# A change to a kernel

A Trainium2 kernel in raw Bass. Each change is traced through the code before it is run; then its result is given, and at the end why.

## The inputs

From the reference program:

~~~python
kernel_name = 'mk_prb_d1_jaxref_r4_a5c8c1'
~~~

The reference program's inputs, by name, type and shape:

~~~text
L0_attn_x: float32 [8, 1024, 256]
L0_attn_Wq: float32 [256, 1024]
L0_attn_bq: float32 [1024]
L0_attn_Wkv: float32 [256, 256]
L0_attn_bkv: float32 [256]
L0_attn_Wo: float32 [1024, 256]
L0_ffn_W_r: float32 [256, 256]
L0_ffn_W_k: float32 [256, 256]
L0_ffn_W_v: float32 [256, 256]
L0_ffn_mu_r: float32 [256]
L0_ffn_mu_k: float32 [256]
~~~

## The kernel

This version passes the check below. Parts that the changes do not touch are left out, as marked.

~~~python
import concourse.bass as bass
from concourse import mybir
from contextlib import ExitStack
B, T, E = 8, 1024, 256
H, D = 8, 128
P = 128
CT = E // P
CHUNK = 256
TPC = CHUNK // P
NC = T // CHUNK
NT = T // P
PAIRS = H // 2
SUB = P // H
STEPS = NT * H
SCALE = float(D) ** -0.5
EPS = 1e-5
MASKED = 1e30
HUGE = 3e38
# ... lines 19 to 28 stand in the diff
SHARED = NT // 2 * H
TURNS = (
    ((0, "FK", 0, 0),
     (1, "XT", 1, 0),
     (4, "Q", 1, 0),
     (6, "Q", 1, 1),
     (10, "FR", 0, 0),
     (10, "Q", 1, 2),
# ... lines 37 to 83 left out
def fillers():
    at = {it: [] for it in range(LAST_IT)}
    for r in range(NT):
        at[WO_AT[r]].append(("WO", r // TPC, r % TPC))
    for c in range(NC):
        for i, kind, ahead, p in TURNS[c]:
            at[c * PER + i].append((kind, c + ahead, p))
    return at
FILL = fillers()
# ... lines 93 to 104 stand in the diff
    for half in range(j, j + n):
        back = 1
        while not halves_of((s - back) % STEPS)[0] <= half < sum(halves_of((s - back) % STEPS)):
            back += 1
        if turned((s - back) % STEPS):
# ... lines 110 to 116 stand in the diff
for k, u in enumerate([u for it in range(SHARED) for u in FILL[it]]):
    G_BANK[u] = (k + 1) % 3
def turns():
    for it in range(LEAD):
        yield 0, it
    for b in range(B - 1):
        for it in range(LEAD, STEPS):
            yield b, it
        for it in range(LEAD):
            yield b, STEPS + it
            yield b + 1, it
    for it in range(LEAD, LAST_IT):
# ... lines 129 to 132 left out
def early(kind):
    return [1] if AT[kind][0] < 0 else []
def absent(b, c):
    return c == NC and b == B - 1
# ... lines 137 to 139 left out
def users_before():
    order = [(None, u) for u in START]
    for b, it in turns():
# ... lines 143 to 147 left out
    last, before = {}, {}
    for b, u in order:
        if u[0] == "S":
            bank = u[1] % 2 + 1
        elif u[0] == "T":
            bank = 3 + (T_FIRST[u[1]] + u[2]) % 2
        else:
            bank = G_BANK.get(u, 0)
        before[b, u] = last.get(bank)
        last[bank] = b, u
# ... lines 158 to 168 stand in the diff
    F, R = mybir.dt.float32, mybir.dt.float32r
    ALU, ACT = mybir.AluOpType, mybir.ActivationFunctionType
    x_v = x_d.rearrange("b (c t p) e -> (b c) p t e", t=TPC, p=P)
    out_v = out_d.rearrange("b (n p) e -> (b n) p e", p=P)
    with ExitStack() as ctx:
        def sb(name, shape, dt=F):
            return ctx.enter_context(nc.sbuf_tensor(name, shape, dt))
        def pb(name, shape):
            return ctx.enter_context(nc.psum_tensor(name, shape, F))
        def sem(name):
            return ctx.enter_context(nc.semaphore(name))
        xt = [sb(f"xt{i}", [P, CT, CHUNK], R) for i in range(2)]
# ... lines 181 to 187 stand in the diff
        wk = [sb(f"wk{i}", [P, CT, E], R) for i in range(2)]
        wkv = [sb(f"wkv{i}", [P, CT, 2 * D], R) for i in range(2)]
        wr = [sb(f"wr{i}", [P, CT, E], R) for i in range(2)]
        kh = [sb(f"kh{i}", [P, CT, CHUNK], R) for i in range(2)]
# ... lines 192 to 204 stand in the diff
        stats = sb("stats", [P, TPC, 6])
        mv = sb("mv", [P, TPC, 2])
        rstd = sb("rstd", [P, TPC])
# ... lines 208 to 210 left out
        qtmp = sb("qtmp", [P, QTMP, 2, CHUNK])
        mix = sb("mix", [P, CT, CHUNK])
        ka = sb("ka", [P, CT, CHUNK])
        gate = sb("gate", [P, TPC, E])
        xn = sb("xn", [P, TPC, E])
        X = sb("X", [P, 10, T // 2])
        bias = sb("bias", [P, 10])
# ... lines 218 to 225 stand in the diff
        pG = pb("pG", [P, 512])
        x_loaded = [sem(f"x_loaded{c}") for c in range(NC)]
        mu_loaded = sem("mu_loaded")
# ... lines 229 to 239 left out
        filled = {k: sem(f"filled_{k}") for k in ("XT", "KV", "KT", "Q", "FK", "FR", "FV", "WO")}
# ... lines 241 to 247 left out
        xt_ready = sem("xt_ready")
        kv_ready = sem("kv_ready")
        kt_hi = sem("kt_hi")
# ... lines 251 to 258 stand in the diff
        q_hi = sem("q_hi")
        q_ready = sem("q_ready")
        q_first = sem("q_first")
# ... lines 262 to 279 left out
        normed = sem("normed")
        turned_ready = sem("turned_ready")
        parked = [sem(f"parked{i}") for i in range(2)]
        landed = [sem(f"landed{i}") for i in range(4)]
        scaled = sem("scaled")
        turned_hi = sem("turned_hi")
        turned_lo = sem("turned_lo")
        t_filled = sem("t_filled")
        t_hi = sem("t_hi")
        t_lo = sem("t_lo")
        pv_done = sem("pv_done")
# ... lines 291 to 305 left out
        LATE = {2: ("wr", slice(0, CT)), 6: ("wv", slice(0, CT)),
                8: ("wo0", slice(0, 2)), 9: ("wo0", slice(2, 4)), 10: ("wo1", slice(0, 2)), 11: ("wo1", slice(2, 4))}
        def x_row(s, lo, hi):
            j, n = halves_of(s)
            return X[:, j:j + n, :].rearrange("p h n -> p (h n)")[:, lo:hi]
        def within_no(b, s):
# ... lines 312 to 319 stand in the diff
            k = G_BANK.get(u, 0)
            return pT[k - 3][:, :] if k > 2 else pS[k - 1][:, 1, :] if k else pG[:, :]
        block = ctx.enter_context(nc.Block())
        @block.sync
        def _(sp):
            sp.dma_start(xtok[:, 0, :, :], x_v[0, :, :, :]).then_inc(x_loaded[0], 16)
            def load(name, src):
                sp.dma_start(STAGE[name], src.rearrange("(t p) n -> p t n", p=P)).then_inc(w_loaded[name], 16)
# ... lines 328 to 330 left out
            sp.wait_ge(w_loaded["wq1"], 16)
            sp.dma_start(xtok[:, 1, :, :], x_v[1, :, :, :]).then_inc(x_loaded[1], 16)
            load("wr", wr_d)
            sp.dma_start(pet[:, CHUNK:T], pet_d[:, CHUNK:T]).then_inc(pet_loaded[1], 16)
            load("wv", wv_d)
            wo_v = wo_d.rearrange("(t p) n -> p t n", p=P)
            for i, name in enumerate(("wo0", "wo1")):
                sp.dma_start(STAGE[name], wo_v[:, i * H // 2:(i + 1) * H // 2, :]).then_inc(w_loaded[name], 16)
            for c in range(2, NC):
                sp.dma_start(xtok[:, c, :, :], x_v[c, :, :, :]).then_inc(x_loaded[c], 16)
            def store(b, c, t):
                sp.wait_ge(out_ready, b * NT + c * TPC + t + 1)
                sp.dma_start(out_v[b * NT + c * TPC + t, :, :], xtok[:, c, t, :]).then_inc(stored[c], 16)
            def reload(b, c):
# ... lines 345 to 382 stand in the diff
                    store(b, r // TPC, r % TPC)
                for r in [r for r in range(1, NT, TPC) if min(WO_AT[r] + 4, LAST_IT - 1) == it]:
                    if b < B - 1:
                        reload(b, r // TPC)
            for c in range(NC):
                sp.wait_ge(stored[c], 16 * TPC * B)
        @block.gpsimd
        def _(pool):
            nc.gpsimd.memset(ident[:, :], 0.0).then_inc(consts, 1)
            nc.gpsimd.memset(half[:, :], -0.5).then_inc(consts, 1)
            nc.gpsimd.memset(mask[:, :], 0.0).then_inc(consts, 1)
# ... lines 394 to 396 left out
            nc.gpsimd.memset(steps_of, MASKED).then_inc(tri_made, 1)
# ... lines 398 to 412 left out
            def split_xt(n):
                pool.wait_ge(xnt_ready, n + 1)
                nc.gpsimd.tensor_tensor(xt[1][:, :, :], xnt[:, :, 1:CHUNK + 1],
                                        xt[0][:, :, :].bitcast(F), ALU.subtract).then_inc(xt_ready, 1)
            def split_v(n, c):
                pool.wait_ge(v_hi, n + 1)
                tiles = slice(c * TPC, (c + 1) * TPC)
                nc.gpsimd.tensor_tensor(v[1][:, tiles, :], kv[:, 0, :].rearrange("p (t n) -> p t n", t=TPC), v[0][:, tiles, :].bitcast(F),
                                        ALU.subtract).then_inc(v_ready, 1)
            def split_q(n, slot, p, i, count=1):
                pool.wait_ge(q_hi, n * PAIRS + p + 1)
                h = 2 * p + i
# ... lines 425 to 454 stand in the diff
                if 0 <= s < STEPS:
                    w = width(s)
                    j = halves_of(s)[0]
                    pool.wait_ge(rec_ready, b * STEPS + s + 1)
                    pool.sem_inc(pool_passed, 1)
                    if packed(s):
                        own = (s % H + 1) * SUB
                        last = x_row(s, s // H * P, (s // H + 1) * P).rearrange("p (i n) -> p i n", i=4)
# ... lines 463 to 474 stand in the diff
                        continue
                    if kind == "XT":
                        split_xt(chunk_no(b, c))
                c, i = it // PER, it % PER
                if it < STEPS:
# ... lines 480 to 483 left out
                    if i == AT["ka_out"][c]:
                        pool.wait_ge(ka_hi, b * NC + c + 1)
                        nc.gpsimd.tensor_tensor(kh[1][:, :, :], ka[:, :, :], kh[0][:, :, :].bitcast(F),
                                                ALU.subtract).then_inc(ka_split, 1)
# ... lines 488 to 507 left out
        def _(act):
# ... lines 509 to 516 left out
            def xt_out(b, c):
# ... lines 518 to 524 left out
                if c % NC:
                    nc.scalar.copy(xnt[:, :, 0:1], xnt[:, :, CHUNK:CHUNK + 1]).then_inc(last_kept, 1)
                high = nc.scalar.copy(xt[0][:, :, :], g)
                if b is None:
                    high.then_inc(xt_first, 1)
# ... lines 530 to 533 left out
                nc.scalar.copy(xnt[:, :, 1:CHUNK + 1], g).then_inc(xnt_ready, 1)
            def kt_out(b, c):
                act.wait_ge(kv_ready, 2 * chunk_no(b, c) + 1)
                k0 = (c % NC) * CHUNK
                nc.scalar.activation(kt[0][:, k0:k0 + CHUNK], kv[:, 0, :], ACT.Copy, scale=-1.0
                                     ).then_inc(kt_hi, 1)
            def v_out(b, c):
                act.wait_ge(v_turned, chunk_no(b, c) + 1)
                if chunk_no(b, c) >= NC:
# ... lines 543 to 548 stand in the diff
                               qtmp[:, p % QTMP, :, :].rearrange("p i (t q) -> p i t q", q=SUB)).then_inc(q_hi, 1)
            def mix_before(n, which):
                if which or n:
                    act.wait_ge(mix_split, 2 * n + which)
                for t in range(CT):
                    m = (1 - which) * CT + t
                    nc.scalar.activation(mix[:, t, :], xnt[:, t, 0:CHUNK], ACT.Copy,
                                         scale=omu[:, m:m + 1]).then_inc(prev_ready, 1)
            def mix_out(n, which):
                if which:
                    act.wait_ge(filled["FK"], n + 1)
                elif n:
                    act.wait_ge(filled["FR"], n)
# ... lines 562 to 582 stand in the diff
                        mix_before(chunk_no(b, c), 1)
                    if i == AT["mixr_out"][c]:
                        mix_out(chunk_no(b, c), 1)
                    if i == AT["ka_out"][c]:
                        act.wait_ge(square_ready, b * NC + c + 1)
                        nc.scalar.copy(kh[0][:, :, :], ka[:, :, :]).then_inc(ka_hi, 1)
                    if i == AT["mixk_prev"][c] and not absent(b, c + 1):
                        act.wait_ge(xnt_ready, chunk_no(b, c + 1) + 1)
# ... lines 591 to 595 left out
                elif it == STEPS + 8 and not absent(b, NC):
                    act.wait_ge(pv_done, (b + 1) * (STEPS // 2))
# ... lines 598 to 634 left out
                if 0 <= first < STEPS and first % 2 == 0:
                    pair = first // 2
# ... lines 637 to 643 left out
                if 0 <= s < STEPS:
# ... lines 645 to 647 left out
                    nc.scalar.activation(x_row(s, 0, w), x_row(s, 0, w), ACT.Exp, bias=bias[:, j:j + 1],
                                         scale=-1.0, accum_out=total[:, j:j + 1]).then_inc(exp_done, 1)
# ... lines 650 to 668 left out
        def _(dve):
            def norm_stats(n):
                slot = n % NC
# ... lines 672 to 682 left out
            def norm_apply(n):
# ... lines 684 to 686 left out
                for t in range(TPC):
                    nc.vector.scalar_tensor_tensor(xn[:, t, :], xtok[:, n % NC, t, :], mv[:, t, 0:1],
                                                   rstd[:, t:t + 1].broadcast_to((P, E)),
                                                   ALU.subtract, ALU.mult).then_inc(xn_ready, 1)
            def kv_out(b, c):
                n = chunk_no(b, c)
                dve.wait_ge(filled["KV"], chunk_no(b, c) + 1)
                g = g_bank("KV", c, 0)
                t0 = (c % NC) * CHUNK
                if n == 1:
# ... lines 697 to 702 stand in the diff
                nc.vector.tensor_scalar(kv[:, 1, :], g[:, CHUNK:2 * CHUNK], bkv[:, 1:2], 0.0, ALU.add, ALU.add
                                        ).then_inc(kv_ready, 1)
            def kt_out(b, c):
                dve.wait_ge(kt_hi, chunk_no(b, c) + 1)
                k0 = (c % NC) * CHUNK
                nc.vector.scalar_tensor_tensor(kt[1][:, k0:k0 + CHUNK], kv[:, 0, :], -1.0,
                                               kt[0][:, k0:k0 + CHUNK].bitcast(F), ALU.mult, ALU.subtract
                                               ).then_inc(kt_ready, 1)
                dve.wait_ge(filled["KT"], chunk_no(b, c) + 1)
                dve.wait_ge(kt_ready, chunk_no(b, c) + 1)
                nc.vector.tensor_copy(kv[:, 0, :], g_bank("KT", c, 0)[:, 0:CHUNK]).then_inc(v_turned, 1)
            def q_out(b, c, p):
                n = chunk_no(b, c)
                dve.wait_ge(filled["Q"], chunk_no(b, c) * PAIRS + p + 1)
                if n * PAIRS + p >= QTMP:
                    dve.wait_ge(q_ready, 2 * (n * PAIRS + p - QTMP + 1))
                    dve.wait_ge(q_first, min(n * PAIRS + p - QTMP + 1, PAIRS))
# ... lines 720 to 722 left out
                for i in range(2):
                    h = 2 * p + i
                    nc.vector.scalar_tensor_tensor(qtmp[:, p % QTMP, i, :],
                                                   g_bank("Q", c, p)[:, i * CHUNK:(i + 1) * CHUNK], bq[:, h:h + 1],
                                                   pet[:, t0:t0 + CHUNK], ALU.add, ALU.add).then_inc(q_sum, 1)
            def token_mix(n, which):
                n = 2 * n + which
                x_now = xnt[:, :, 1:CHUNK + 1]
                dve.wait_ge(prev_ready, n * CT + CT)
                for t in range(CT):
                    m = (1 - which) * CT + t
# ... lines 734 to 739 stand in the diff
                dve.wait_ge(w_hi[name], done)
                nc.vector.tensor_tensor(W[name][1][:, tiles, :], STAGE[name][:, tiles, :],
                                        W[name][0][:, tiles, :].bitcast(F), ALU.subtract).then_inc(w_lo[name], 1)
            def split_first(p):
                dve.wait_ge(q_hi, p + 1)
                nc.vector.tensor_tensor(qt[1][:, 0, :, 2 * p, :],
                                        qtmp[:, p % QTMP, 0, :].rearrange("p (t q) -> p t q", q=SUB),
                                        qt[0][:, 0, :, 2 * p, :].bitcast(F), ALU.subtract).then_inc(q_first, 1)
# ... lines 748 to 750 left out
            nc.vector.tensor_reduce(mask[:, T - SUB:T], steps_of.rearrange("p h c -> p c h"),
                                    mybir.AxisListType.X, ALU.max).then_inc(tri_ready, 1)
            dve.wait_ge(xt_first, 1)
            nc.vector.tensor_tensor(xt[1][:, :, :], g_bank("XT", 0, 0).rearrange("p (t n) -> p t n", t=CT),
                                    xt[0][:, :, :].bitcast(F), ALU.subtract).then_inc(xt_ready, 1)
# ... lines 756 to 776 left out
            def turn(b, it):
                s = it - 2
                if 0 <= s < STEPS:
                    j = halves_of(s)[0]
                    dve.wait_ge(exp_done, b * STEPS + s + 1)
                    nc.vector.reciprocal(rec[:, j:j + 1], total[:, j:j + 1]).then_inc(rec_ready, 1)
                s = it - V_LAG
                if s in TURNED:
                    nk = s // H + 1
                    k = turned_no(b, s)
                    dve.wait_ge(normed, b * N_BODY + N_FIRST[s + 1])
                    if scaled_by_act(s):
                        dve.wait_ge(scaled, b * C_FIRST[STEPS] + C_FIRST[s + 1])
                    if k >= 2:
                        dve.wait_ge(parked[k % 2], 16 * (k // 2))
                    nc.vector.transpose(Y[:, k % 2, :, 0:nk, :].rearrange("p a k c -> p k a c"),
# ... lines 793 to 818 stand in the diff
                    n = chunk_no(b, c)
                    if kind == "XT":
                        if c == NC:
# ... lines 822 to 828 left out
                    elif kind == "FV":
                        dve.wait_ge(tanh_ready, n + 1)
                        dve.wait_ge(filled["FV"], n + 1)
                        nc.vector.scalar_tensor_tensor(gate[:, :, :], gate[:, :, :], 1.0,
                                                       g_bank(kind, c, p).rearrange("p (t n) -> p t n", t=TPC),
                                                       ALU.add, ALU.mult).then_inc(gated_ready, 1)
                        dve.wait_ge(gated_ready, n + 1)
                        nc.vector.scalar_tensor_tensor(xtok[:, c, :, :], gate[:, :, :], 0.5, xtok[:, c, :, :],
                                                       ALU.mult, ALU.add).then_inc(mixed, 1)
# ... lines 838 to 854 left out
                if 0 <= first < STEPS and first % 2 == 0:
                    pair = first // 2
# ... lines 857 to 882 left out
            for b, it in turns():
                turn(b, it)
                if b == 0 and it in LATE:
                    name, tiles = LATE[it]
                    weight_lo(name, tiles, len([x for i, x in LATE.items() if i <= it and x[0] == name]))
        @block.tensor
        def _(pe):
            PASSES = ((0, 0), (0, 1), (1, 0))
            def product(out, terms, start=True, stop=True):
                n = len(terms) * len(PASSES)
                k = 0
                for a, m in terms:
                    for i, j in PASSES:
                        last = nc.tensor.matmul(out, a[i], m[j], start=start and k == 0, stop=stop and k == n - 1)
# ... lines 897 to 925 left out
            def fill(b, u):
# ... lines 927 to 931 left out
                if kind == "XT":
                    pe.wait_ge(xn_ready, n * TPC + TPC)
                    for ct in range(CT):
                        for t in range(TPC):
                            o = ct * CHUNK + t * P
                            last = nc.tensor.transpose(out[:, o:o + P], xn[:, t, ct * P:(ct + 1) * P], ident[:, :])
                elif kind == "KV":
                    pe.wait_ge(xt_ready, n + 1)
                    for i in range(2):
                        last = product(out[:, i * CHUNK:(i + 1) * CHUNK],
                                       [([w[:, ct, i * D:(i + 1) * D] for w in wkv],
                                         [x[:, ct, :] for x in xt]) for ct in range(CT)])
                elif kind == "KT":
                    pe.wait_ge(kv_ready, 2 * n + 2)
                    for t in range(TPC):
                        last = nc.tensor.transpose(out[:, t * P:(t + 1) * P], kv[:, 1, t * P:(t + 1) * P], ident[:, :])
                elif kind == "Q":
                    pe.wait_ge(xt_ready, n + 1)
                    for i in range(2):
                        h = 2 * p + i
                        last = product(out[:, i * CHUNK:(i + 1) * CHUNK],
                                       [([w[:, ct, h * D:(h + 1) * D] for w in wq],
                                         [x[:, ct, :] for x in xt]) for ct in range(CT)])
                elif kind == "FK":
                    pe.wait_ge(mix_split, (b * NC + c) * 2 + 1)
                    for j in range(CT):
                        last = product(out[:, j * CHUNK:(j + 1) * CHUNK],
                                       [([w[:, ct, j * P:(j + 1) * P] for w in wk],
                                         [m[:, ct, :] for m in mh]) for ct in range(CT)])
                elif kind == "FR":
                    pe.wait_ge(mix_split, (b * NC + c) * 2 + 2)
                    for t in range(TPC):
                        last = product(out[:, t * E:(t + 1) * E],
                                       [([m[:, ct, t * P:(t + 1) * P] for m in mh],
                                         [w[:, ct, :] for w in wr]) for ct in range(CT)])
                elif kind == "FV":
                    pe.wait_ge(ka_split, b * NC + c + 1)
                    for t in range(TPC):
                        last = product(out[:, t * E:(t + 1) * E],
                                       [([m[:, ct, t * P:(t + 1) * P] for m in kh],
                                         [w[:, ct, :] for w in wv]) for ct in range(CT)])
                elif kind == "WO":
                    pe.wait_ge(o_hi, (b * NT + c * TPC + p + 1) * PAIRS)
                    for i, j in PASSES:
                        if i:
                            pe.wait_ge(o_lo, (b * NT + c * TPC + p + 1) * PAIRS)
                        for h in range(H):
                            last = nc.tensor.matmul(out[:, 0:E], ot[i][:, h, :], wo[j][:, h, :],
                                                    start=(i, j, h) == (0, 0, 0), stop=i == 1 and h == H - 1)
                last.then_inc(filled[kind], 1)
            def turn(b, it):
                first_row = b == 0
                s = it - T_LAG
                if 0 <= s < STEPS and not turned(s):
                    pe.wait_ge(normed, b * N_BODY + N_FIRST[s + 1])
                    if scaled_by_act(s):
                        pe.wait_ge(scaled, b * C_FIRST[STEPS] + C_FIRST[s + 1])
                    for m, (k, nk) in enumerate(t_banks(s)):
                        u = T_FIRST[s] + m
                        if BEFORE[b, ("T", s, m)]:
                            wait_emptied(*BEFORE[b, ("T", s, m)])
                        for i in range(nk):
                            last = nc.tensor.transpose(pT[u % 2][:, i * P:(i + 1) * P],
                                                       x_row(s, (k + i) * P, (k + i + 1) * P), ident[:, :])
                        last.then_inc(t_filled, 1)
# ... lines 997 to 999 left out
                for u in FILL[it]:
                    if u[0] != "WO" and u != ("KT", NC, 0) and not absent(b, u[1]):
                        fill(b, u)
                part = it - PV_LAG
                if 0 <= part < STEPS:
# ... lines 1005 to 1040 stand in the diff
                    qi = s // H
                    c = qi // TPC
                    w = width(s)
                    n = chunk_no(b, c)
                    if s % PER == 0:
                        pe.wait_ge(kt_ready, n + 1)
                        pe.wait_ge(q_ready, n * H + H)
                        if first_row and s == 0:
                            pe.wait_ge(q_first, PAIRS)
# ... lines 1050 to 1055 left out
                    for a in range(halves):
                        last = product(pS[s % 2][:, a, 0:wn],
# ... lines 1058 to 1095 left out
def kernel(L0_attn_x, L0_attn_Wq, L0_attn_bq, L0_attn_Wkv, L0_attn_bkv, L0_attn_Wo, L0_ffn_W_r, L0_ffn_W_k,
# ... lines 1097 to 1101 left out
    arrays = {
# ... lines 1103 to 1109 left out
        "bq": np.asarray(L0_attn_bq).reshape(H, D).T,
        "bkv": np.asarray(L0_attn_bkv).reshape(2, D).T,
        "mu": np.concatenate([np.asarray(L0_ffn_mu_r).reshape(CT, P), np.asarray(L0_ffn_mu_k).reshape(CT, P)]).T,
        "pet": pe.T,
    }
    arrays = {name: np.ascontiguousarray(a) for name, a in arrays.items()}
    nc = bacc.Bacc("TRN2", target_bir_lowering=False, num_devices=1, dynamic_dma_scratch_size=1024)
# ... lines 1117 to 1123 stand in the diff
~~~

## The check

Each version is built for the chip and then run in the instruction-level simulator with its race detector on. The run must end, and the outputs must be finite and agree with the reference within bounds. A version can fail by a data race, a semaphore race, a deadlock, NaN or inf, wrong values, a read of memory that it has not written, or a refusal by the build. The simulator fills memory that was never written with NaN and refuses most reads of bytes that still belong to an earlier tile.

## Change 1, to the kernel above

~~~diff
--- before.py
+++ after.py
@@ -19,10 +19,16 @@
 T_LAG = 6
 PV_LAG = 8
 V_LAG = 3
-H_LAG = (7, 7)
-L_LAG = (7, 8)
+F_LAG = (4, 4, 4, 4, 4, 4, 4, 4)
+H_LAG = (7, 7, 7, 7, 7, 7, 7, 7)
+L_LAG = ((7, 8), (7, 8), (7, 8), (7, 8), (7, 8), (7, 8), (7, 8), (7, 8))
+MODE = ("0000", "0000", "1111", "1111", "1111", "1111", "1111", "1111")
+SCALED = ()
+EARLY = (0, 0, 0, 0, 0, 0, 0, 0)
 C_LAG = 2
-QTMP = 4
+QTMP = 3
+ADDED = 4
+ADD_ROW = 4
 LEAD = 11
 PER = TPC * H
 LAST_IT = STEPS + LEAD
@@ -93,12 +99,18 @@
 START = [("XT", 0, 0), ("KV", 0, 0), ("Q", 0, 0), ("KT", 0, 0)] + [("Q", 0, p) for p in range(1, PAIRS)]
 def halves_of(s):
     return HALVES[s], 1 if s < SHARED else 2
+def turns_of(s):
+    return int(MODE[s // H][s % H // 2])
 def turned(s):
-    return s >= 16 and s % 2 == 0
+    return s % 2 < turns_of(s)
 def packed(s):
     return s >= H and s % H < 2
+def sign(s):
+    return -1.0 if turned(s) else 1.0
+def summed_by_dma(s):
+    return turned(s) and not packed(s) and s // H >= ADD_ROW
 def zeroed(s):
-    return P - (s % H + 1) * SUB
+    return (s + 1) % 2 * SUB
 def turned_before(s):
     j, n = halves_of(s)
     found = []
@@ -110,7 +122,7 @@
             found.append((TURNED.index((s - back) % STEPS), s < back))
     return found
 def scaled_by_act(s):
-    return not packed(s) and (s > 999)
+    return s in SCALED and not packed(s)
 def width(s):
     return s // H * P + (s % H + 1) * SUB
 G_BANK = dict(zip(START, (0, 1, 2, 3, 4, 0, 2)))
@@ -158,11 +170,13 @@
     return before
 T_FIRST = [sum(len(t_banks(r)) for r in range(s)) for s in range(STEPS + 1)]
 T_BODY = T_FIRST[STEPS]
-N_FIRST = [sum((SUB * 2 if packed(r) else P) > (r % H + 1) * SUB for r in range(s))
-           + sum((not scaled_by_act(r)) + packed(r) for r in range(s)) for s in range(STEPS + 1)]
+N_FIRST = [sum((r + 1) % 2 + (not scaled_by_act(r)) + packed(r) for r in range(s)) for s in range(STEPS + 1)]
 N_BODY = N_FIRST[STEPS]
 TURNED = [s for s in range(STEPS) if turned(s)]
-WITHIN = [s for s in TURNED if packed(s)]
+SUMMED = [s for s in TURNED if summed_by_dma(s)]
+OTHERS = [s for s in TURNED if not summed_by_dma(s)]
+FETCHED = [s for s in range(0, STEPS, 2) if turned(s)]
+WITHIN = [s for s in FETCHED if packed(s)]
 C_FIRST = [sum(1 for r in range(s) if scaled_by_act(r)) for s in range(STEPS + 1)]
 BEFORE = users_before()
 def build(nc, x_d, wq_d, wkv_d, wo_d, wr_d, wk_d, wv_d, bq_d, bkv_d, mu_d, pet_d, out_d, park_d):
@@ -181,7 +195,7 @@
         mh = [sb(f"mh{i}", [P, CT, CHUNK], R) for i in range(2)]
         wv = [sb(f"wv{i}", [P, CT, E], R) for i in range(2)]
         kt = [sb(f"kt{i}", [P, T], R) for i in range(2)]
-        pt = [sb(f"pt{i}", [P, 2, NT, 2 * P], R) for i in range(2)]
+        pt = [sb(f"pt{i}", [P, 2 + i, 2 * NT * P], R) for i in range(2)]
         wo = [sb(f"wo{i}", [P, H, E], R) for i in range(2)]
         gap = sb("gap", [P, 16])
         wq = [sb(f"wq{i}", [P, CT, H * D], R) for i in range(2)]
@@ -192,13 +206,14 @@
         qt = [sb(f"qt{i}", [P, 2, CHUNK // SUB, H, SUB], R) for i in range(2)]
         v = [sb(f"v{i}", [P, NT, D], R) for i in range(2)]
         vs = sb("vs", [P, TPC, D], R)
+        vn = sb("vn", [P, NT, D], R)
         ot = [sb(f"ot{i}", [P, H, P], R) for i in range(2)]
         bq = sb("bq", [P, H])
         mu = sb("mu", [P, 4])
         omu = sb("omu", [P, 4])
         bkv = sb("bkv", [P, 2])
         pet = sb("pet", [P, T])
-        mask = sb("mask", [P, T])
+        mask = sb("mask", [P, T], mybir.dt.bfloat16)
         ident = sb("ident", [P, P])
         xtok = sb("xtok", [P, NC, TPC, E])
         kv = sb("kv", [P, 2, CHUNK])
@@ -218,8 +233,7 @@
         total = sb("total", [P, 10])
         rec = sb("rec", [P, 10])
         Y = sb("Y", [P, 2, 4, NT, 32])
-        Z = sb("Z", [P, 2, 4, NT, 32])
-        steps_of = Z[:, 0, 0, 0:4, :].rearrange("p k c -> p (k c)").rearrange("p (h c) -> p h c", h=H)
+        steps_of = X[:, 9, 0:P].rearrange("p (h c) -> p h c", h=H)
         pS = [pb(f"pS{i}", [P, 2, 512]) for i in range(2)]
         pT = [pb(f"pT{i}", [P, 512]) for i in range(2)]
         pO = pb("pO", [P, 512])
@@ -251,8 +265,11 @@
         kt_ready = sem("kt_ready")
         v_turned = sem("v_turned")
         v_hi = sem("v_hi")
+        v_neg = sem("v_neg")
+        added = [sem(f"added{i}") for i in range(ADDED)]
         v_ready = sem("v_ready")
         vs_zero = sem("vs_zero")
+        x_zero = sem("x_zero")
         vs_loaded = sem("vs_loaded")
         within_lo = sem("within_lo")
         q_sum = sem("q_sum")
@@ -312,8 +329,17 @@
             return b * len(WITHIN) + WITHIN.index(s)
         def turned_no(b, s):
             return b * len(TURNED) + TURNED.index(s)
-        def pt_of(i, s):
-            return pt[i][:, s // 2 % 2, :, s % 2 * P:(s % 2 + 1) * P]
+        def fetched_no(b, s):
+            return b * len(FETCHED) + FETCHED.index(s - s % 2)
+        def added_no(b, s):
+            return b * len(SUMMED) + SUMMED.index(s)
+        def lo_no(b, s):
+            return b * len(OTHERS) + OTHERS.index(s)
+        def pair_no(b, s):
+            return b * (STEPS // 2) + s // 2
+        def pt_of(i, b, s):
+            nk = s // H + 1
+            return pt[i][:, pair_no(b, s) % (2 + i), 0:2 * nk * P].rearrange("p (t a k c) -> p t a k c", t=2, a=4, c=32)
         def chunk_no(b, c):
             return 0 if b is None else b * NC + c
         def g_bank(*u):
@@ -345,38 +371,42 @@
                 sp.wait_ge(stored[c], (b + 1) * (16 * TPC))
                 sp.dma_start(xtok[:, c, :, :], x_v[b * NC + NC + c, :, :, :]).then_inc(x_loaded[c], 16)
             def park(b, s):
-                k, nk = turned_no(b, s), s // H + 1
+                k, m, nk = turned_no(b, s), fetched_no(b, s), s // H + 1
+                t = s % 2
                 sp.wait_ge(turned_ready, k + 1)
-                if k >= 4:
-                    sp.wait_ge(landed[k % 4], 64 * (k // 4))
-                sp.dma_start(park_d[k % 4, :, :, 0:nk * 32],
+                if m >= 4:
+                    sp.wait_ge(landed[m % 4], 64 * (m // 4))
+                sp.dma_start(park_d[m % 4, t, :, :, 0:nk * 32],
                              Y[:, k % 2, :, 0:nk, :].rearrange("p a k c -> p a (k c)")).then_inc(parked[k % 2], 16)
             def fetch(b, s):
-                k, nk = turned_no(b, s), s // H + 1
-                sp.wait_ge(parked[k % 2], 16 * (k // 2 + 1))
-                if k >= 2:
-                    sp.wait_ge(turned_lo, k - 1)
-                    done = (k - 2) // len(TURNED), TURNED[(k - 2) % len(TURNED)]
-                    if done[1] in WITHIN:
-                        sp.wait_ge(within_lo, within_no(*done) + 1)
+                g, m, nk = pair_no(b, s), fetched_no(b, s), s // H + 1
+                tiles = turns_of(s)
+                for t in range(tiles):
+                    k = turned_no(b, s + t)
+                    sp.wait_ge(parked[k % 2], 16 * (k // 2 + 1))
+                if g >= 3:
+                    sp.wait_ge(pv_done, g - 2)
                 for q in range(4):
-                    sp.dma_start(Z[32 * q:32 * (q + 1), k % 2, :, 0:nk, :].rearrange("r a k c -> r a (k c)"),
-                                 park_d[k % 4, :, q, 0:nk * 32].rearrange("(a r) n -> r a n", a=4)
-                                 ).then_inc(landed[k % 4], 16)
+                    rows = pt[1][32 * q:32 * (q + 1), g % 3, 0:tiles * nk * P].bitcast(F)
+                    sp.dma_start(rows.rearrange("r (x n) -> r x n", n=nk * 32),
+                                 park_d[m % 4, 0:tiles, :, q, 0:nk * 32].rearrange("t (a r) n -> r (t a) n", a=4)
+                                 ).then_inc(landed[m % 4], 16)
             def stack(b, c):
                 n = b * NC + c
                 sp.wait_ge(v_ready, n + 1)
                 if n:
                     sp.wait_ge(pv_done, (n * TPC - 1) * PAIRS + 1)
                 tiles = slice(c * TPC, (c + 1) * TPC)
-                for q, i in enumerate((0, 0, 1)):
-                    sp.dma_start(vs[32 * q:32 * (q + 1), :, :].bitcast(F), v[i][0:32, tiles, :].bitcast(F)
+                sp.wait_ge(v_neg, n + 1)
+                for q, part in enumerate((v[0], vn, v[1])):
+                    sp.dma_start(vs[32 * q:32 * (q + 1), :, :].bitcast(F), part[0:32, tiles, :].bitcast(F)
                                  ).then_inc(vs_loaded, 16)
             for b, it in turns():
                 if it < STEPS and it % PER == (2 if it >= PER else 11):
                     stack(b, it // PER)
-                if it - V_LAG - 1 in TURNED:
-                    fetch(b, it - V_LAG - 1)
+                for s in FETCHED:
+                    if s + F_LAG[s // H] == it:
+                        fetch(b, s)
                 if it - V_LAG in TURNED:
                     park(b, it - V_LAG)
                 for r in [r for r in range(NT) if min(WO_AT[r] + 1, LAST_IT - 1) == it]:
@@ -425,30 +455,31 @@
                 nc.gpsimd.tensor_tensor(qt[1][:, slot, :, h, :],
                                         qtmp[:, p % QTMP, i, :].rearrange("p (t q) -> p t q", q=SUB),
                                         qt[0][:, slot, :, h, :].bitcast(F), ALU.subtract).then_inc(q_ready, count)
+            def split_both(n, slot, p):
+                pool.wait_ge(q_hi, n * PAIRS + p + 1)
+                nc.gpsimd.tensor_tensor(qt[1][:, slot, :, 2 * p:2 * p + 2, :].rearrange("p t i q -> p i t q"),
+                                        qtmp[:, p % QTMP, :, :].rearrange("p i (t q) -> p i t q", q=SUB),
+                                        qt[0][:, slot, :, 2 * p:2 * p + 2, :].bitcast(F).rearrange("p t i q -> p i t q"),
+                                        ALU.subtract).then_inc(q_ready, 2)
             def split_mix(n, which):
                 pool.wait_ge(mix_hi, 2 * n + which + 1)
                 nc.gpsimd.tensor_tensor(mh[1][:, :, :], mix[:, :, :], mh[0][:, :, :].bitcast(F),
                                         ALU.subtract).then_inc(mix_split, 1)
             def turn(b, it):
-                for s in [s for s in TURNED if s + L_LAG[s % 2] == it]:
-                    nk = s // H + 1
-                    k = turned_no(b, s)
-                    pool.wait_ge(turned_hi, k + 1)
-                    whole = nk - packed(s)
-                    nc.gpsimd.tensor_tensor(pt_of(1, s)[:, 0:whole, :].rearrange("p k (a c) -> p a k c", a=4),
-                                            Z[:, k % 2, :, 0:whole, :],
-                                            pt_of(0, s)[:, 0:whole, :].rearrange("p k (a c) -> p a k c", a=4).bitcast(F),
-                                            ALU.subtract).then_inc(turned_lo, 1)
-                for kind, c, p in FILL[it - 2] if it > 1 else []:
-                    if absent(b, c):
-                        continue
-                    if kind == "Q":
-                        split_q(chunk_no(b, c), c % 2, p, 1)
+                for s in [s for s in TURNED if s - s % 2 + L_LAG[s // H][s % 2] == it]:
+                    whole = s // H + 1 - packed(s)
+                    pool.wait_ge(turned_hi, fetched_no(b, s) + 1)
+                    low, high = [pt_of(i, b, s)[:, s % 2, :, 0:whole, :].rearrange("p a k c -> p a (k c)") for i in (1, 0)]
+                    if summed_by_dma(s):
+                        k = added_no(b, s)
+                        pool.dma_start(low.bitcast(F), high.bitcast(F), accum_op=ALU.add).then_inc(added[k % ADDED], 16)
+                    else:
+                        nc.gpsimd.tensor_tensor(low, low.bitcast(F), high.bitcast(F), ALU.add).then_inc(turned_lo, 1)
                 for kind, c, p in FILL[it - 1] if it else []:
                     if absent(b, c):
                         continue
                     if kind == "Q":
-                        split_q(chunk_no(b, c), c % 2, p, 0)
+                        split_both(chunk_no(b, c), c % 2, p)
                     elif kind == "KT" and c < NC:
                         split_v(chunk_no(b, c), c)
                 s = it - 2
@@ -463,12 +494,12 @@
                         if own < 2 * SUB:
                             nc.gpsimd.memset(last[:, :, own:2 * SUB], 0.0).then_inc(normed, 1)
                         nc.gpsimd.tensor_scalar(last[:, 1:4, 0:own], last[:, 0:1, 0:own].broadcast_to((P, 3, own)),
-                                                rec[:, j:j + 1], 1.0, ALU.mult, ALU.mult).then_inc(normed, 1)
+                                                rec[:, j:j + 1], sign(s), ALU.mult, ALU.mult).then_inc(normed, 1)
                         pool.wait_ge(normed, b * N_BODY + N_FIRST[s + 1] - 1)
                     elif zeroed(s):
                         nc.gpsimd.memset(x_row(s, w, w + zeroed(s)), 0.0).then_inc(normed, 1)
                     if not scaled_by_act(s):
-                        nc.gpsimd.tensor_scalar(x_row(s, 0, w), x_row(s, 0, w), rec[:, j:j + 1], 1.0,
+                        nc.gpsimd.tensor_scalar(x_row(s, 0, w), x_row(s, 0, w), rec[:, j:j + 1], sign(s),
                                                 ALU.mult, ALU.mult).then_inc(normed, 1)
                 for kind, c, p in FILL[it]:
                     if absent(b, c):
@@ -543,6 +574,8 @@
                     act.wait_ge(vs_loaded, 48 * (chunk_no(b, c) - NC + 1))
                 tiles = slice((c % NC) * TPC, (c % NC + 1) * TPC)
                 nc.scalar.copy(v[0][:, tiles, :], kv[:, 0, :].rearrange("p (t n) -> p t n", t=TPC)).then_inc(v_hi, 1)
+                nc.scalar.activation(vn[:, tiles, :], kv[:, 0, :].rearrange("p (t n) -> p t n", t=TPC), ACT.Copy,
+                                     scale=-1.0).then_inc(v_neg, 1)
             def q_out(b, c, p):
                 act.wait_ge(q_sum, (chunk_no(b, c) * PAIRS + p) * 2 + 2)
                 nc.scalar.copy(qt[0][:, c % 2, :, 2 * p:2 * p + 2, :].rearrange("p t i q -> p i t q"),
@@ -562,21 +595,22 @@
                 act.wait_ge(mix_ready, (2 * n + which + 1) * CT)
                 nc.scalar.copy(mh[0][:, :, :], mix[:, :, :]).then_inc(mix_hi, 1)
             def turn(b, it):
-                for s in [s for s in TURNED if s + H_LAG[s % 2] == it]:
-                    nk = s // H + 1
-                    k = turned_no(b, s)
+                for s in [s for s in FETCHED if s + H_LAG[s // H] == it]:
+                    m = fetched_no(b, s)
                     if b or s // 2 > 1:
-                        act.wait_ge(pv_done, b * (STEPS // 2) + s // 2 - 1)
-                    act.wait_ge(landed[k % 4], 64 * (k // 4 + 1))
-                    nc.scalar.copy(pt_of(0, s)[:, 0:nk, :].rearrange("p k (a c) -> p a k c", a=4),
-                                   Z[:, k % 2, :, 0:nk, :]).then_inc(turned_hi, 1)
+                        act.wait_ge(pv_done, pair_no(b, s) - 1)
+                    act.wait_ge(landed[m % 4], 64 * (m // 4 + 1))
+                    high, raw = [pt_of(i, b, s)[:, 0:turns_of(s), :, :, :].rearrange("p t a k c -> p (t a k c)")
+                                 for i in (0, 1)]
+                    nc.scalar.activation(high, raw.bitcast(F), ACT.Copy, scale=-1.0).then_inc(turned_hi, 1)
                 s = it - T_LAG
                 if 0 <= s < STEPS:
                     for m, (k, nk) in enumerate(t_banks(s)):
                         u = T_FIRST[s] + m
                         act.wait_ge(t_filled, b * T_BODY + u + 1)
-                        nc.scalar.copy(pt_of(0, s)[:, k:k + nk, :],
-                                       pT[u % 2][:, 0:nk * P].rearrange("p (k n) -> p k n", n=P)).then_inc(t_hi, 1)
+                        nc.scalar.copy(pt_of(0, b, s)[:, s % 2, :, k:k + nk, :].rearrange("p a k c -> p k a c"),
+                                       pT[u % 2][:, 0:nk * P].rearrange("p (k a c) -> p k a c", a=4, c=32)
+                                       ).then_inc(t_hi, 1)
                 c, i = it // PER, it % PER
                 if it < STEPS:
                     if i == AT["mixr_prev"][c]:
@@ -697,6 +731,7 @@
                     dve.wait_ge(pet_loaded[1], 16)
                 if not (b is None):
                     dve.wait_ge(v_ready, n)
+                    dve.wait_ge(v_neg, n)
                     dve.wait_ge(filled["KT"], n)
                 nc.vector.scalar_tensor_tensor(kv[:, 0, :], g[:, 0:CHUNK], bkv[:, 0:1], pet[:, t0:t0 + CHUNK],
                                                ALU.add, ALU.add).then_inc(kv_ready, 1)
@@ -734,6 +769,8 @@
                     nc.vector.scalar_tensor_tensor(mix[:, t, :], x_now[:, t, :], mu[:, m:m + 1], mix[:, t, :],
                                                    ALU.mult, ALU.add).then_inc(mix_ready, 1)
             nc.vector.memset(vs[96:P, :, :].bitcast(F), 0.0).then_inc(vs_zero, 1)
+            nc.vector.memset(X[:, 6:9, 0:E], 0.0).then_inc(x_zero, 1)
+            nc.vector.memset(X[:, 9, P:E], 0.0).then_inc(x_zero, 1)
             norm_stats(0)
             nc.vector.memset(xnt[:, :, 0:1], 0.0).then_inc(xnt_zero, 1)
             def weight_lo(name, tiles, done=1):
@@ -793,26 +830,26 @@
                                         x_row(s, 0, nk * P).rearrange("p (k a c) -> p k a c", a=4, c=32)
                                         ).then_inc(turned_ready, 1)
                 s = it - T_LAG
-                for w in [w for w in WITHIN if w + H_LAG[w % 2] + 1 == it]:
-                    last = w // H
-                    dve.wait_ge(turned_hi, turned_no(b, w) + 1)
-                    within = pt_of(0, w)[32:64, last, :].rearrange("p (a c) -> p a c", a=4)
-                    nc.vector.tensor_tensor(within, Z[32:64, turned_no(b, w) % 2, :, last, :], within.bitcast(F),
-                                            ALU.subtract).then_inc(within_lo, 1)
+                for w in [w for w in WITHIN if w + H_LAG[w // H] + 1 == it]:
+                    dve.wait_ge(turned_hi, fetched_no(b, w) + 1)
+                    within, raw = [pt_of(i, b, w)[32:64, 0:turns_of(w), :, w // H, :] for i in (0, 1)]
+                    nc.vector.tensor_tensor(within, raw.bitcast(F), within.bitcast(F), ALU.add).then_inc(within_lo, 1)
                 if 0 <= s < STEPS:
                     for m, (k, nk) in enumerate(t_banks(s)):
                         u = T_FIRST[s] + m
                         dve.wait_ge(t_hi, b * T_BODY + u + 1)
+                        high, low = [pt_of(i, b, s)[:, s % 2, :, :, :].rearrange("p a k c -> p k a c") for i in range(2)]
                         whole = nk - (packed(s) and k + nk == s // H + 1)
                         if whole:
-                            low = nc.vector.tensor_tensor(pt_of(1, s)[:, k:k + whole, :],
-                                                          pT[u % 2][:, 0:whole * P].rearrange("p (k n) -> p k n", n=P),
-                                                          pt_of(0, s)[:, k:k + whole, :].bitcast(F), ALU.subtract)
+                            last = nc.vector.tensor_tensor(low[:, k:k + whole, :, :], high[:, k:k + whole, :, :].bitcast(F),
+                                                           pT[u % 2][:, 0:whole * P].rearrange("p (k a c) -> p k a c", a=4, c=32),
+                                                           ALU.subtract)
                         if whole < nk:
-                            within = pt_of(0, s)[32:64, s // H, :]
-                            low = nc.vector.tensor_tensor(within, pT[u % 2][32:64, whole * P:nk * P], within.bitcast(F),
-                                                          ALU.subtract)
-                        low.then_inc(t_lo, 1)
+                            within = high[32:64, s // H, :, :]
+                            last = nc.vector.tensor_tensor(within, within.bitcast(F),
+                                                           pT[u % 2][32:64, whole * P:nk * P].rearrange("p (a c) -> p a c", a=4),
+                                                           ALU.subtract)
+                        last.then_inc(t_lo, 1)
                 for kind, c, p in FILL[it]:
                     if absent(b, c):
                         continue
@@ -1005,36 +1042,43 @@
                     pair = part // 2
                     nk = part // H + 1
                     plain = nk - packed(2 * pair)
+                    summed = pO[:, 0:2 * P].rearrange("p (t a c) -> p t a c", t=2, a=4)
                     work = [(k, i, j) for i, j in ((0, 0), (1, 0), (0, 1)) for k in range(plain)]
-                    early = len(work) // 2 if nk > 8 else 0
+                    early = EARLY[nk - 1] * plain
                     for n in range(early, len(work)) if part % 2 else range(early):
                         k, i, j = work[n]
                         if n == 0:
                             if pair % (PER // 2) == 0:
                                 pe.wait_ge(v_ready, b * NC + part // PER + 1)
+                                pe.wait_ge(v_neg, b * NC + part // PER + 1)
                             if pair or not first_row:
                                 pe.wait_ge(o_lo, b * (STEPS // 2) + pair)
+                            if turned(2 * pair):
+                                pe.wait_ge(turned_hi, fetched_no(b, part) + 1)
                             for s in (2 * pair + 1, 2 * pair):
-                                if turned(s):
-                                    pe.wait_ge(turned_hi, turned_no(b, s) + 1)
-                                else:
+                                if not turned(s):
                                     pe.wait_ge(t_hi, b * T_BODY + T_FIRST[s + 1])
                         if n == 2 * plain:
                             for s in (2 * pair + 1, 2 * pair):
                                 if turned(s):
-                                    pe.wait_ge(turned_lo, turned_no(b, s) + 1)
+                                    if summed_by_dma(s):
+                                        pe.wait_ge(added[added_no(b, s) % ADDED], 16 * (added_no(b, s) // ADDED + 1))
+                                    else:
+                                        pe.wait_ge(turned_lo, lo_no(b, s) + 1)
                                 else:
                                     pe.wait_ge(t_lo, b * T_BODY + T_FIRST[s + 1])
-                        last = nc.tensor.matmul(pO[:, 0:2 * P], v[i][:, k, :], pt[j][:, pair % 2, k, :],
+                        own = (part % H // 2 + 1) * 2 * SUB if k == nk - 1 else P
+                        last = nc.tensor.matmul(summed, (vn if j else v[i])[0:own, k, :],
+                                                pt_of(j, b, part)[0:own, :, :, k, :],
                                                 start=n == 0, stop=n == 3 * nk - 1)
                     if part % 2:
                         if packed(2 * pair):
                             pe.wait_ge(vs_loaded, 48 * (b * NC + part // PER + 1))
-                            for s in (2 * pair, 2 * pair + 1):
-                                if s in WITHIN:
-                                    pe.wait_ge(within_lo, within_no(b, s) + 1)
-                            last = nc.tensor.matmul(pO[:, 0:2 * P], vs[:, part // H % TPC, :],
-                                                    pt[0][:, pair % 2, nk - 1, :], start=False, stop=True)
+                            if 2 * pair in WITHIN:
+                                pe.wait_ge(within_lo, within_no(b, 2 * pair) + 1)
+                            last = nc.tensor.matmul(summed, vs[:, part // H % TPC, :],
+                                                    pt_of(0, b, part)[:, :, :, nk - 1, :],
+                                                    start=False, stop=True)
                         last.then_inc(pv_done, 1)
                 s = it
                 if s < STEPS:
@@ -1117,7 +1161,7 @@
     args = [nc.dram_tensor(name + "_dram", a.shape, mybir.dt.from_np(a.dtype), kind="ExternalInput").ap()
             for name, a in arrays.items()]
     out = nc.dram_tensor("out_dram", (B, T, E), mybir.dt.float32, kind="ExternalOutput").ap()
-    park = nc.dram_tensor("park_dram", (4, P, 4, T // 4), mybir.dt.float32, kind="Internal").ap()
+    park = nc.dram_tensor("park_dram", (4, 2, P, 4, T // 4), mybir.dt.float32, kind="Internal").ap()
     build(nc, *args, out, park)
     r = run_bass_kernel_spmd(nc, [{name + "_dram": a for name, a in arrays.items()}], core_ids=[0])
     return r.results[0]["out_dram"]
~~~

### Trace

1. Hunks in order.
   - Constants: `F_LAG`, `H_LAG`, `L_LAG` per row, `MODE`, `QTMP` 4→3, `ADDED`, `ADD_ROW`.
   - Helpers: `turned`, `sign`, `summed_by_dma`, `zeroed`, `scaled_by_act`, `N_FIRST`, `SUMMED`, `OTHERS`, `FETCHED`, `WITHIN`.
   - Buffers: `pt` reshaped (2 and 3 slots), `vn` added, `mask` bf16, `Z` removed, `steps_of` moved to `X[:, 9, 0:P]`.
   - Semaphores `v_neg`, `added[4]`, `x_zero`; index functions and `pt_of`.
   - SP: `park`, `fetch` into `pt[1]`, `stack` from `vn`.
   - Pool: `split_both`, sum of low part by add or accumulating DMA, `sign(s)`.
   - ACT: `vn` written; high part is the negated raw. DVE: wait on `v_neg`, two memsets of `X`, `within`, low parts. PE: `vn`, `own`, new waits. DRAM `park` gains a dimension.

2. Sets. `MODE` rows 0–1 give 0, rows 2–7 give 1, so `turned(s)` is even s ≥ 16, as before. `FETCHED` equals `TURNED` (24 steps), and `tiles` is always 1. `SUMMED` is s%8 in 2, 4, 6 of rows 4–7, 12 steps; `OTHERS` is the other 12.

3. Space in bytes per partition: `pt[1]` +8192, `vn` 8·128·4 = +4096, `mask` −2048, `qtmp` −2048, `Z` −8192. The net is 0, so space closes.

4. Signs. A turned row is scaled by −1, so raw = −p. ACT with `scale=-1.0` gives high ≈ p; low = raw + high = −(p − high). A plain row has low = high − pT, the same sign. PE multiplies low by `vn` = −v. The packed quarter 32:64 holds −low and `vs` rows 32:64 now come from `vn`. The products agree in every branch.

5. Layout. `pt_of` is (t a k c) with nk·128 per tile. `fetch` writes rows 32q.. as (t a) by nk·32, from `park_d[m % 4, 0:1, (a r), q]`. The t stride is 128·1024 and the a extent is 4·32·1024, so (t a) groups legally. Four quarters cover all partitions and all nk·128 columns, so ACT's read of raw is fully written.

6. Can `fetch` overwrite a slot in use? For s=16, g=8, the slot is 2, whose last user is pair 5. `sp.wait_ge(pv_done, g - 2)` asks 6, which is pair 5 done. PE waits `turned_hi`, `turned_lo` or `added`, `t_lo` and `within_lo` before that count, so all other readers and writers are behind it. The DVE low write of an odd s follows `t_filled` and `t_hi`. PE issues that transpose at s+6, after PV of older pairs, and the skill page on TensorE says matmuls complete in program order. This closes.

7. Could SP block? Fetch at it=s+4 needs pair g−3, whose odd part 2g−5 is multiplied at it 2g+3 = s+3. The last fetch, s=62, is at it 66 and needs pair 28 or older: g=31, pair 28 at it 65. There is no cycle.

8. `added`: for k=0 and k=4 the semaphore is shared. DMA 4 is issued after its `turned_hi`, which followed `pv_done` for the pair two back, so PE has consumed DMA 0's full 16. The wait 16·(k//4+1) cannot be met early. The Trainium skill's DMA page warns about exactly such shared counts and about other writes beside an accumulate; the landed fetch precedes it through `landed` and `turned_hi`. Accumulation is issued from Pool, the only issuer that page allows.

9. `landed[m % 4]`: `park` for m+4 waits 64·(m//4) of the earlier cycle, and fetch m+4 follows. `parked[k % 2]`: SP does fetch s at s+4 and park s+2 at s+5. Neither count mixes.

10. `N_FIRST`: even s does one memset (packed: own=16 < 32; plain: `zeroed`=16), odd s does none. Then there is one scale, plus one if packed. It matches `(r+1)%2 + 1 + packed`. The wait `N_FIRST[s+1] - 1` in the packed branch counts correctly.

11. Less zeroing: does a transpose read unwritten `X`? For s=18, width 304 plus 16 leaves 320:384 as old bytes. PE contracts `[0:own]`, own = 32, 64, 96, 128 for the last k, equal to the odd step's width. So stale finite values never enter a sum; only never-written bytes matter. The memsets cover halves 6–8 in 0:256 and half 9 in 128:256, with `steps_of` filling 0:128. The rest depends on `STAGE`, whose lines are left out. Sizes fit staged weights there (six halves are 3072 floats, four upper halves 1024), but this is not printed.

12. `x_zero` has no printed waiter. The memsets stand before `norm_stats(0)` on the DVE queue, which the skill calls strict FIFO. Later X writes come behind DVE's own wait on `kt_ready` in `kt_out`, which a DVE instruction after the memsets raises. PE sees X after `normed`, `rec_ready` from DVE. Nothing printed breaks that chain.

13. `QTMP` = 3: `q_out` for chunk 0, p=3 now waits `q_ready` 2 and `q_first` 1. `q_first` comes from `split_first(0)` on DVE itself. If the prologue runs all `q_out` first, DVE stops. The prologue (756–776) is left out, so this stays open. In later chunks, p=3 waits p=0, split by Pool one turn after its fill, since `split_both` adds 2. That is met.

14. `v_neg`: ACT writes `vn` after `v[0]` and the same `vs_loaded` guard. `kv_out` waits `v_neg` n before rewriting `kv[:, 0, :]`; `stack` and PE wait n+1. Reuse in the next batch is under the same guard as `v[0]`, and PE reads `v[0]` and `vn` in the same pass group.

15. Operands: DVE `within` takes both inputs at partitions 32:64; the PSUM form has one PSUM input. Matmul starts at partition 0, with 256 output columns in one bank. The `stop` flag falls on n=3·nk−1 when plain, on `vs` when packed. `mask` in bf16 holds 1e30 within its range.

16. Forecast: the printed counts close. The riskiest new access is the fetch into `pt[1]`, closed by `sp.wait_ge(pv_done, g - 2)`. What remains is possible only: the prologue order under `QTMP` 3 and the coverage of `X`. A pass is expected.

Verdict before the run: it passes the check (chance of passing: 69 in 100).

### Result

The version passed the check. It also gave the right result on a Trainium2 chip.

## Why change 1 passed

A near version failed with a data race:

~~~text
RaceCondition: Single-core race (core 0)
READ(vn) without proper synchronization with prior op WRITE(vn) which is Activation instruction #303, but this READ is only synchronized with Activation instructions through #302.
Prior Instruction I-5876 : ACT Activation out=[dt.float32r@vn_set:[[1024, 128], [1, 256]]] in=[dt.float32@kv_set:[[512, 128], [1, 256]], 0, -1, 0] func=ActivationFunctionType.Copy  update:S[v_neg]++1
[cut]
~~~

From that version to this one:

~~~diff
--- before.py
+++ after.py
@@ -1051,4 +1051,5 @@
                             if pair % (PER // 2) == 0:
                                 pe.wait_ge(v_ready, b * NC + part // PER + 1)
+                                pe.wait_ge(v_neg, b * NC + part // PER + 1)
                             if pair or not first_row:
                                 pe.wait_ge(o_lo, b * (STEPS // 2) + pair)
~~~

The new buffer `vn` is written by ACT in `v_out`, by `nc.scalar.activation(vn[:, tiles, :], ...).then_inc(v_neg, 1)`, just after `v[0]` is copied with `v_hi`. PE then reads it in the low passes through `(vn if j else v[i])[0:own, k, :]`.

The older wait, `pe.wait_ge(v_ready, ...)`, covers only Pool's split. `split_v` waits `v_hi`, so `v_ready` proves that ACT finished the `v[0]` copy, one instruction before the `vn` write. The line that orders the `vn` write is `pe.wait_ge(v_neg, b * NC + part // PER + 1)`.

The near version lacked exactly that line. Its message names a READ of `vn` and the Activation WRITE that carries `update:S[v_neg]++1`. That write is Activation #303, while the read is "only synchronized with Activation instructions through #302". Instruction #302 is likely the `v[0]` copy. The message does not print the reader; likely it is the PE matmul with j=1.

The rule comes from the message: a read must be ordered after the very instruction that wrote the bytes, not after its predecessor on that engine. Bass's language rules also require waits across engines. The other users of `vn` and its source wait separately: `sp.wait_ge(v_neg, n + 1)` in `stack`, and `dve.wait_ge(v_neg, n)` in `kv_out`.

The trace in hindsight. Step 14 holds the deciding fact, "PE wait n+1", though its closing ranked the fetch into `pt[1]` as riskiest; the near version shows that `vn` was the place with one line between it and a race.

Step 9 misstates one wait: with m as the earlier index, the park for m+4 waits 64·(m//4 + 1), since the code's `64 * (m // 4)` uses that park's own index. Its conclusion, "Neither count mixes", holds: fetch k waits 16·(k//2+1) on `parked[k % 2]`, and SP issues park k+2 only after fetch k, three turns later within a batch.

Step 13 checks only p=3, so "the printed counts close" in step 16 is too strong. Slots are taken by `p % QTMP`, so p=0 of a later chunk reuses the slot of p=3 of the chunk before, while its printed `q_ready` wait counts only through p=1 of that chunk. The pass shows that another order covers this reuse, likely the `xt_ready` wait of the Q fill, which follows Pool's earlier splits.

Steps 11 and 13 rested on left-out lines (`STAGE`, the prologue, 756 to 776 as marked). The pass settles both for the simulator: no unwritten read and no deadlock with `QTMP = 3`. The chip gave the right result too.

To carry over. When a change adds a second output written by a later instruction of an engine, check that each reader waits on that instruction's own semaphore or on another increment that proves it complete, since a wait derived only from the preceding instruction leaves it unordered.
